# A change to a kernel

A Trainium2 kernel in Tile. Each change is traced through the code before it is run; then its result is given, and at the end why.

## The inputs

The reference program's inputs, by name, type and shape:

~~~text
x: float32 [4, 256, 256]
itok_BxS_13_99985: int32 [4, 256]
ctx_2048: float32 [4, 256, 256]
itok_BxS_0_1023: int32 [4, 256]
mask_BxSx4224_bf0: bool [4, 256, 528]
L0_ffn_gate_w: float32 [256, 768]
L0_ffn_up_w: float32 [256, 768]
L0_ffn_down_w: float32 [768, 256]
L0_ffn_gate_scale: float32 [768]
L0_ffn_up_scale: float32 [768]
L0_ffn_down_scale: float32 [256]
L1_ffn_w1: float32 [704, 256]
L1_ffn_w2: float32 [256, 704]
L1_ffn_w3: float32 [704, 256]
L2_xattn_wq: float32 [256, 256]
L2_xattn_wk: float32 [256, 256]
L2_xattn_wv: float32 [256, 256]
L2_xattn_wo: float32 [256, 256]
L2_ffn_gate_w: float32 [1024, 256]
L2_ffn_gate_b: float32 [1024]
L2_ffn_val_w: float32 [1024, 256]
L2_ffn_val_b: float32 [1024]
L2_ffn_out_w: float32 [256, 1024]
L2_ffn_out_b: float32 [256]
L3_xattn_W_kvc: float32 [256, 64]
L3_xattn_W_dq: float32 [256, 96]
L3_xattn_W_uq: float32 [96, 2048]
L3_xattn_W_qr: float32 [96, 1024]
L3_xattn_W_uk: float32 [64, 2048]
L3_xattn_W_kr: float32 [64, 64]
L3_xattn_W_uv: float32 [64, 2048]
L3_xattn_W_o: float32 [2048, 256]
L3_ffn_gate_w: float32 [256, 64]
L3_ffn_gate_proj_w: float32 [64, 256, 96]
L3_ffn_up_proj_w: float32 [64, 256, 96]
L3_ffn_down_proj_w: float32 [64, 96, 256]
~~~

## The kernel

This version passes the check below.

~~~python
from contextlib import ExitStack
import numpy as np
import concourse.bacc as bacc
import concourse.bass as bass
import concourse.tile as tile
from concourse import mybir
from concourse._compat import with_exitstack
from concourse.bass_utils import run_bass_kernel_spmd
from concourse.masks import make_identity
F32 = mybir.dt.float32
BF16 = mybir.dt.bfloat16
I32 = mybir.dt.int32
AF = mybir.ActivationFunctionType
ALU = mybir.AluOpType
AX = mybir.AxisListType
P = 128
B, S, D = 4, 256, 256
NTOK = B * S
NT = NTOK // P
CH = 512
NCH = NTOK // CH
TPC = CH // P
LN_EPS = 1e-5
QEPS = 1e-5
ROUND = 1.5 * 2.0**23
E0, VOCAB_PER_E0 = 4, 12500 // 4
I0 = 768
H1, DH1 = 8, 32
I1 = 704
I2 = 1024
H3, HD3, R3, QC3, KVC3, LOOKBACK = 16, 128, 64, 96, 64, 8
NEG = 1e30
E3, I3, K3 = 64, 96, 8
GU_GROUP, DN_GROUP = 4, 8
CAP = 192
RPP = 2 * CAP // P
NROWS = E3 * CAP
def chunks_of(n):
    return [(i, min(P, n - i)) for i in range(0, n, P)]
@with_exitstack
def model(ctx: ExitStack, tc: tile.TileContext, a: dict, out: bass.AP):
    nc = tc.nc
    PSUM = bass.MemoryType.PSUM
    const = ctx.enter_context(tc.tile_pool(name="const", bufs=1))
    stage = ctx.enter_context(tc.tile_pool(name="stage", bufs=8))
    psum = ctx.enter_context(tc.tile_pool(name="psum", bufs=2, space=PSUM))
    small = ctx.enter_context(tc.tile_pool(name="small", bufs=6))
    acts = ctx.enter_context(tc.tile_pool(name="acts", bufs=2))
    dram = ctx.enter_context(tc.tile_pool(name="dram", bufs=1, space=bass.MemoryType.DRAM))
    def ps_mm(shape, name):
        return psum.tile(shape, F32, tag="mm", name=name, bufs=4)
    def ps_tp(shape, name, dtype=F32):
        return psum.tile(shape, dtype, tag="tp", name=name, bufs=2)
    def ps_acc(shape, name):
        return psum.tile(shape, F32, tag="acc", name=name, bufs=2)
    def staged(parts, cols, name):
        t = stage.tile([P, 2048], F32, tag="stg", name=name)
        return t[:parts, :cols]
    def act2(shape, name, dtype=F32):
        return acts.tile(shape, dtype, tag="act2", name=name, bufs=12)
    def act4(shape, name):
        return acts.tile(shape, F32, tag="act4", name=name, bufs=8)
    def scal(n, name):
        return small.tile([P, n], F32, tag=f"s{n}", name=name)
    xb = [const.tile([P, 2, D], F32, tag=f"x{b}", name=f"x{b}") for b in range(B)]
    def x_t(t):
        return xb[t // 2][:, t % 2, :]
    for b in range(B):
        nc.sync.dma_start(xb[b], a["x"][b].rearrange("(h p) d -> p h d", p=P))
    ctxT = const.tile([P, 2, NTOK], F32, tag="ctxT", name="ctxT")
    nc.scalar.dma_start(ctxT, a["ctxT"].rearrange("(c p) r -> p c r", p=P))
    ids = const.tile([P, 2 * NT], I32, tag="ids", name="ids")
    nc.sync.dma_start(ids, a["ids"])
    ident = const.tile([P, P], F32, tag="ident", name="ident")
    make_identity(nc, ident)
    identb = const.tile([P, P], BF16, tag="identb", name="identb")
    nc.vector.tensor_copy(identb, ident)
    ones = const.tile([P, P], F32, tag="ones", name="ones")
    nc.gpsimd.memset(ones, 1.0)
    mhalf = const.tile([P, 1], F32, tag="mhalf", name="mhalf")
    nc.gpsimd.memset(mhalf, -0.5)
    w0 = []
    for name in ("w0_gate", "w0_up"):
        t = staged(P, 2 * I0, name)
        nc.sync.dma_start(
            t.rearrange("p (c i) -> p c i", c=2), a[name].rearrange("(c p) i -> p c i", p=P)
        )
        w0.append(t)
    t = staged(P, 6 * D, "w0_down")
    nc.sync.dma_start(
        t.rearrange("p (c d) -> p c d", c=6), a["w0_down"].rearrange("(c p) d -> p c d", p=P)
    )
    w0.append(t)
    sc0 = const.tile([P, 12], F32, tag="sc0", name="sc0")
    nc.sync.dma_start(sc0, a["w0_scales"])
    def row_bcast(name, n):
        t = const.tile([P, n], F32, tag=name, name=name)
        nc.sync.dma_start(t, a[name].partition_broadcast(P))
        return t
    dsc0 = row_bcast("w0_dscale", D)
    cx = const.tile([P, NT, D], F32, tag="cx", name="cx")
    nc.sync.dma_start(cx, a["ctx"].rearrange("b (h p) d -> p (b h) d", p=P))
    def layernorm(t):
        st = small.tile([P, 6], F32, tag="bst", name="bst")
        nc.vector.bn_stats(st, x_t(t))
        mv = scal(2, "mv")
        nc.vector.bn_aggr(mv, st)
        rstd = scal(1, "rstd")
        nc.gpsimd.tensor_scalar(rstd, mv[:, 1:2], LN_EPS, None, ALU.add)
        nc.gpsimd.tensor_tensor(rstd, rstd, mhalf, ALU.pow)
        h = acts.tile([P, D], F32, tag="h", name="h", bufs=4)
        nc.vector.tensor_scalar(h, x_t(t), mv[:, 0:1], rstd, ALU.subtract, ALU.mult)
        return h
    def ln_transposed(c):
        hT = act4([P, 2, CH], "hT")
        for k in range(TPC):
            h = layernorm(c * TPC + k)
            tp = ps_tp([P, 2, P], "tp_h")
            for dc in range(2):
                nc.tensor.transpose(tp[:, dc, :], h[:, dc * P : (dc + 1) * P], ident)
            nc.scalar.copy(hT[:, :, k * P : (k + 1) * P], tp)
        return hT
    def add_to_x(t, y):
        nc.vector.tensor_add(x_t(t), y, x_t(t))
    def softmax_rows(e, s, rows, scale):
        nb = scal(rows, "nb")
        nc.vector.tensor_reduce(nb, s, AX.X, ALU.max, negate=True)
        if scale != 1.0:
            nc.gpsimd.tensor_scalar(nb, nb, scale, None, ALU.mult)
        tot = scal(rows, "tot")
        for r in range(rows):
            nc.scalar.activation(
                e[:, r, :], s[:, r, :], AF.Exp, bias=nb[:, r : r + 1], scale=scale,
                accum_out=tot[:, r : r + 1],
            )
        inv = scal(rows, "inv")
        nc.vector.reciprocal(inv, tot)
        for r in range(rows):
            nc.vector.tensor_scalar_mul(e[:, r, :], e[:, r, :], inv[:, r : r + 1])
    def fp8_round(w):
        m = act4(w.shape, "q8")
        nc.vector.tensor_scalar(
            m.bitcast(I32), w.bitcast(I32), 0x7F800000, None, ALU.bitwise_and
        )
        nc.vector.tensor_scalar(m, m, 2.0**-6, 1.5 * 2.0**20, ALU.max, ALU.mult)
        nc.vector.tensor_add(w, w, m)
        nc.vector.tensor_sub(w, w, m)
        nc.vector.tensor_scalar(m, w, 1.1 * 2.0**119, 0.0, ALU.mult, ALU.mult)
        nc.gpsimd.tensor_add(w, w, m)
    def ternary(parts, n_weights, name):
        ab = scal(len(parts), name + "_ab")
        nc.gpsimd.memset(ab, 0.0)
        for k, (w, _) in enumerate(parts):
            nc.vector.tensor_reduce(
                ab[: w.shape[0], k : k + 1], w, AX.X, ALU.add, apply_absolute_value=True
            )
        ps = ps_acc([P, len(parts)], "ps_ab")
        nc.tensor.matmul(ps, ones, ab, start=True, stop=True)
        mean = const.tile([P, 1], F32, tag=name + "_m", name=name + "_m")
        nc.vector.tensor_reduce(mean, ps, AX.X, ALU.add)
        nc.vector.tensor_scalar(mean, mean, 1.0 / n_weights, QEPS, ALU.mult, ALU.max)
        inv = scal(1, name + "_i")
        nc.vector.reciprocal(inv, mean)
        for w, q in parts:
            r = inv[: w.shape[0]]
            nc.vector.tensor_scalar(w, w, r, 1.0, ALU.mult, ALU.min)
            nc.vector.tensor_scalar(w, w, -1.0, ROUND, ALU.max, ALU.add)
            nc.vector.tensor_scalar(q, w, ROUND, None, ALU.subtract)
        return mean
    def quantise(src, n, c_w):
        am = scal(1, "am")
        nc.vector.tensor_reduce(am, src, AX.X, ALU.max, apply_absolute_value=True)
        nc.vector.tensor_scalar(am, am, QEPS, None, ALU.max)
        s = scal(1, "qs")
        nc.vector.reciprocal(s, am)
        nc.vector.tensor_scalar(s, s, 127.0, None, ALU.mult)
        big = act4([P, n], "qbig")
        nc.vector.tensor_scalar(big, src, s, ROUND, ALU.mult, ALU.add)
        q = act2([P, n], "q", BF16)
        nc.vector.tensor_scalar(q, big, ROUND, None, ALU.subtract)
        back = []
        for c in c_w:
            k = scal(1, "qb")
            nc.vector.tensor_scalar(k, am, c, 1.0 / 127.0, ALU.mult, ALU.mult)
            back.append(k)
        return q, back
    def transposed_bf16(q, n):
        cs = chunks_of(n)
        tp = ps_tp([P, len(cs), P], "tp_q", BF16)
        qT = act2([P, len(cs), P], "qT", BF16)
        for k, (o, w) in enumerate(cs):
            nc.tensor.transpose(tp[:w, k, :], q[:, o : o + w], identb)
        full = n // P
        nc.scalar.copy(qT[:, :full, :], tp[:, :full, :])
        if n % P:
            nc.scalar.copy(qT[: n % P, full, :], tp[: n % P, full, :])
        return qT
    idf = const.tile([P, 2 * NT], F32, tag="idf", name="idf")
    nc.vector.tensor_copy(idf, ids)
    emask = const.tile([P, E0, NT], F32, tag="emask", name="emask")
    for e in range(E0):
        lo, hi = float(e * VOCAB_PER_E0), float((e + 1) * VOCAB_PER_E0)
        m = emask[:, e, :]
        if e == 0:
            nc.vector.tensor_scalar(m, idf[:, :NT], hi, None, ALU.is_lt)
        elif e == E0 - 1:
            nc.vector.tensor_scalar(m, idf[:, :NT], lo, None, ALU.is_ge)
        else:
            below = scal(NT, "below")
            nc.vector.tensor_scalar(below, idf[:, :NT], hi, None, ALU.is_lt)
            nc.vector.scalar_tensor_tensor(m, idf[:, :NT], lo, below, ALU.is_ge, ALU.mult)
    def ctx_rows(dc, b, o, n):
        return ctxT[:, dc, b * S + o : b * S + o + n]
    for c in range(NCH):
        hT = ln_transposed(c)
        for e in range(E0):
            gu = act4([P, 2, CH], "gu0")
            for fc in range(2):
                ps = ps_mm([P, CH], "ps_p")
                for dc in range(2):
                    nc.tensor.matmul(
                        ps, ctx_rows(dc, e, fc * P, P), hT[:, dc, :],
                        start=dc == 0, stop=dc == 1,
                    )
                g = act2([P, CH], "g0")
                nc.scalar.activation(g, ps, AF.Silu)
                nc.vector.tensor_mul(gu[:, fc, :], ps, g)
            for k in range(TPC):
                t = c * TPC + k
                y = ps_acc([P, D], "ps_y")
                for fc in range(2):
                    nc.tensor.matmul(
                        y, gu[:, fc, k * P : (k + 1) * P], ctx_rows(fc, e, 0, D),
                        start=fc == 0, stop=fc == 1,
                    )
                nc.vector.scalar_tensor_tensor(
                    x_t(t), y, emask[:, e, t : t + 1], x_t(t), ALU.mult, ALU.add
                )
    for w in w0:
        for half in range(2):
            n = w.shape[1] // 2
            fp8_round(w[:, half * n : (half + 1) * n])
    wg0 = w0[0].rearrange("p (c i) -> p c i", c=2)
    wu0 = w0[1].rearrange("p (c i) -> p c i", c=2)
    wd0 = w0[2].rearrange("p (c d) -> p c d", c=6)
    st1 = []
    for name in ("w1_1", "w1_3"):
        t = staged(P, 2 * I1, name)
        nc.sync.dma_start(
            t.rearrange("p (c i) -> p c i", c=2), a[name].rearrange("(c p) i -> p c i", p=P)
        )
        st1.append(t)
    t = staged(P, 6 * D, "w1_2")
    nc.sync.dma_start(
        t[:, : 5 * D].rearrange("p (c d) -> p c d", c=5),
        a["w1_2"][: 5 * P].rearrange("(c p) d -> p c d", p=P),
    )
    nc.sync.dma_start(t[: I1 - 5 * P, 5 * D :], a["w1_2"][5 * P :])
    st1.append(t)
    for c in range(NCH):
        hT = ln_transposed(c)
        fuse = [act4([P, 2, CH], "fuse") for _ in range(3)]
        for ic in range(6):
            pg, pu = ps_mm([P, CH], "ps_g"), ps_mm([P, CH], "ps_u")
            for ps, w in ((pg, wg0), (pu, wu0)):
                for dc in range(2):
                    nc.tensor.matmul(
                        ps, w[:, dc, ic * P : (ic + 1) * P], hT[:, dc, :],
                        start=dc == 0, stop=dc == 1,
                    )
            g = act2([P, CH], "g1")
            nc.scalar.activation(g, pg, AF.Silu, scale=sc0[:, ic : ic + 1])
            nc.vector.scalar_tensor_tensor(
                fuse[ic // 2][:, ic % 2, :], pu, sc0[:, 6 + ic : 7 + ic], g, ALU.mult, ALU.mult
            )
        for k in range(TPC):
            y = ps_acc([P, D], "ps_y")
            for ic in range(6):
                nc.tensor.matmul(
                    y, fuse[ic // 2][:, ic % 2, k * P : (k + 1) * P], wd0[:, ic, :],
                    start=ic == 0, stop=ic == 5,
                )
            ys = acts.tile([P, D], F32, tag="ys", name="ys", bufs=2)
            nc.vector.tensor_mul(ys, y, dsc0)
            nc.gpsimd.tensor_add(x_t(c * TPC + k), ys, x_t(c * TPC + k))
    q1 = [const.tile([P, 2 * I1], BF16, tag=f"q1{k}", name=f"q1{k}") for k in range(2)]
    q12 = const.tile([P, 6 * D], BF16, tag="q12", name="q12")
    mean1 = [ternary([(st1[k], q1[k])], I1 * D, f"t1{k}") for k in range(2)]
    lastp = I1 - 5 * P
    mean12 = ternary(
        [(st1[2][:, : 5 * D], q12[:, : 5 * D]), (st1[2][:lastp, 5 * D :], q12[:lastp, 5 * D :])],
        I1 * D, "t12",
    )
    w2x = {}
    w2_all = staged(P, 8 * D, "w2_all").rearrange("p (w c e) -> p w c e", w=4, c=2)
    for k, name in enumerate(("w2_q", "w2_k", "w2_v", "w2_o")):
        w2x[name] = w2_all[:, k]
        nc.sync.dma_start(w2x[name], a[name].rearrange("(c p) e -> p c e", p=P))
    st2 = []
    for name, c in (("w2_gate", 2), ("w2_val", 2), ("w2_out", 8)):
        t = staged(P, 2 * I2, name)
        nc.sync.dma_start(
            t.rearrange("p (c i) -> p c i", c=c), a[name].rearrange("(c p) i -> p c i", p=P)
        )
        st2.append(t)
    b2g, b2v, b2o = row_bcast("b2_gate", I2), row_bcast("b2_val", I2), row_bcast("b2_out", D)
    for t in range(NT):
        b, half = t // 2, t % 2
        h = layernorm(t)
        o = ps_acc([P, S], "ps_o")
        for j in range(P // DH1):
            r = slice(j * DH1, (j + 1) * DH1)
            s = ps_mm([P, 2, S], "ps_s")
            for mt in range(2):
                nc.tensor.matmul(
                    s[:, mt, :], h[r, mt * P : (mt + 1) * P], cx[r, t, :], start=True, stop=True
                )
            e = act2([P, 2, S], "e1")
            softmax_rows(e, s, 2, DH1**-0.5)
            tp = ps_tp([P, 2, S], "tp_e")
            for n in range(2):
                for mt in range(2):
                    nc.tensor.transpose(
                        tp[:, n, mt * P : (mt + 1) * P], e[:, mt, n * P : (n + 1) * P], ident
                    )
            eT = act2([P, 2, S], "eT1")
            nc.scalar.copy(eT, tp)
            for n in range(2):
                nc.tensor.matmul(
                    o[r, :], ctx_rows(n, b, half * P + j * DH1, DH1), eT[:, n, :],
                    start=n == 0, stop=n == 1,
                )
        add_to_x(t, o)
    for t in range(NT):
        h = layernorm(t)
        q, (k1, k3) = quantise(h, D, mean1)
        qT = transposed_bf16(q, D)
        gv = []
        for w, n in ((q1[0], "g"), (q1[1], "u")):
            pair = []
            for nh in range(2):
                ps = ps_mm([P, I1 // 2], "ps_" + n)
                for dc in range(2):
                    o = dc * I1 + nh * (I1 // 2)
                    nc.tensor.matmul(
                        ps, qT[:, dc, :], w[:, o : o + I1 // 2], start=dc == 0, stop=dc == 1
                    )
                pair.append(ps)
            gv.append(pair)
        hh = act4([P, I1], "hh1")
        for nh in range(2):
            cols = slice(nh * (I1 // 2), (nh + 1) * (I1 // 2))
            g = act2([P, I1 // 2], "g2")
            nc.scalar.activation(g, gv[0][nh], AF.Silu, scale=k1)
            nc.vector.scalar_tensor_tensor(hh[:, cols], gv[1][nh], k3, g, ALU.mult, ALU.mult)
        q, (k2,) = quantise(hh, I1, [mean12])
        qT = transposed_bf16(q, I1)
        y = ps_acc([P, D], "ps_y")
        cs = chunks_of(I1)
        for k, (_, w) in enumerate(cs):
            nc.tensor.matmul(
                y, qT[:w, k, :], q12[:w, k * D : (k + 1) * D],
                start=k == 0, stop=k == len(cs) - 1,
            )
        nc.vector.scalar_tensor_tensor(x_t(t), y, k2, x_t(t), ALU.mult, ALU.add)
    q2 = [const.tile([P, 2 * I2], BF16, tag=f"q2{k}", name=f"q2{k}") for k in range(3)]
    mean2 = [ternary([(st2[k], q2[k])], I2 * D, f"t2{k}") for k in range(3)]
    w3 = {}
    for name, cols in (("w3_kvc", KVC3), ("w3_dq", QC3)):
        w3[name] = const.tile([P, 2, cols], F32, tag=name, name=name)
        nc.sync.dma_start(w3[name], a[name].rearrange("(c p) e -> p c e", p=P))
    for name in ("w3_kr", "w3_krot"):
        w3[name] = const.tile([KVC3, R3], F32, tag=name, name=name)
        nc.sync.dma_start(w3[name], a[name])
    rope = const.tile([P, 2, S], F32, tag="rope", name="rope")
    nc.sync.dma_start(rope[KVC3:, :, :], a["rope"])
    wq3 = staged(QC3, H3 * P, "wq3").rearrange("c (h k) -> c h k", h=H3)
    nc.sync.dma_start(wq3[:, :, KVC3:], a["w3_qr"].rearrange("c (h r) -> c h r", h=H3))
    wrot3 = const.tile([QC3, H3, R3], F32, tag="wrot3", name="wrot3")
    nc.sync.dma_start(wrot3, a["w3_qrot"].rearrange("c (h r) -> c h r", h=H3))
    uqT = staged(P, H3 * QC3, "w3_uqT").rearrange("p (h c) -> p h c", h=H3)
    nc.sync.dma_start(uqT, a["w3_uqT"])
    kv_st = staged(P, 2 * H3 * KVC3, "w3_ukvT")
    ukT = kv_st[:, : H3 * KVC3].rearrange("p (h c) -> p h c", h=H3)
    uvT = kv_st[:, H3 * KVC3 :].rearrange("p (h c) -> p h c", h=H3)
    nc.sync.dma_start(ukT, a["w3_ukT"])
    nc.sync.dma_start(uvT, a["w3_uvT"])
    wo3 = []
    for k in range(2):
        t = staged(P, 8 * D, f"w3_o{k}").rearrange("p (h e) -> p h e", h=8)
        nc.sync.dma_start(
            t, a["w3_o"][k * 8 * HD3 : (k + 1) * 8 * HD3].rearrange("(h p) e -> p h e", p=HD3)
        )
        wo3.append(t)
    gate3 = const.tile([P, 2, E3], F32, tag="gate3", name="gate3")
    nc.sync.dma_start(gate3, a["w3_gate"].rearrange("(c p) e -> p c e", p=P))
    for c in range(NCH):
        hT = ln_transposed(c)
        qk = []
        for name in ("w2_q", "w2_k"):
            dst = act4([P, 2, CH], name + "T")
            for ec in range(2):
                ps = ps_mm([P, CH], "ps_qk")
                for dc in range(2):
                    nc.tensor.matmul(
                        ps, w2x[name][:, dc, ec * P : (ec + 1) * P], hT[:, dc, :],
                        start=dc == 0, stop=dc == 1,
                    )
                nc.scalar.copy(dst[:, ec, :], ps)
            qk.append(dst)
        qT, kT = qk
        vn = act4([P, TPC, D], "vn")
        for k in range(TPC):
            ps = ps_acc([P, D], "ps_v")
            for dc in range(2):
                nc.tensor.matmul(
                    ps, hT[:, dc, k * P : (k + 1) * P], w2x["w2_v"][:, dc, :],
                    start=dc == 0, stop=dc == 1,
                )
            nc.vector.tensor_copy(vn[:, k, :], ps)
        for bb in range(CH // S):
            b, o = c * (CH // S) + bb, bb * S
            eT = act4([P, 4, S], "eT2")
            for qt in range(2):
                s = ps_mm([P, 1, 2 * S], "ps_s2")
                for half in range(2):
                    for ec in range(2):
                        keys = kT[:, ec, o : o + S] if half else ctx_rows(ec, b, 0, S)
                        nc.tensor.matmul(
                            s[:, 0, half * S : (half + 1) * S],
                            qT[:, ec, o + qt * P : o + (qt + 1) * P], keys,
                            start=ec == 0, stop=ec == 1,
                        )
                e = act2([P, 1, 2 * S], "e2")
                softmax_rows(e, s, 1, D**-0.5)
                tp = ps_tp([P, 4, P], "tp_e2")
                for kc in range(4):
                    nc.tensor.transpose(tp[:, kc, :], e[:, 0, kc * P : (kc + 1) * P], ident)
                nc.scalar.copy(eT[:, :, qt * P : (qt + 1) * P], tp)
            po = ps_mm([P, 2, S], "ps_oT")
            for ec in range(2):
                for kc in range(4):
                    v = cx[:, 2 * b + kc, :] if kc < 2 else vn[:, 2 * bb + kc - 2, :]
                    nc.tensor.matmul(
                        po[:, ec, :], v[:, ec * P : (ec + 1) * P], eT[:, kc, :],
                        start=kc == 0, stop=kc == 3,
                    )
            oT = act2([P, 2, S], "oT")
            nc.vector.tensor_copy(oT, po)
            for qt in range(2):
                y = ps_acc([P, D], "ps_y")
                for ec in range(2):
                    nc.tensor.matmul(
                        y, oT[:, ec, qt * P : (qt + 1) * P], w2x["w2_o"][:, ec, :],
                        start=ec == 0, stop=ec == 1,
                    )
                add_to_x(2 * b + qt, y)
    for t in range(NT):
        h = layernorm(t)
        q, (kg, kv) = quantise(h, D, mean2[:2])
        qT = transposed_bf16(q, D)
        hh = act4([P, I2], "hh2")
        for nh in range(2):
            cols = slice(nh * CH, (nh + 1) * CH)
            pre = []
            for w, k, bias in ((q2[0], kg, b2g), (q2[1], kv, b2v)):
                ps = ps_mm([P, CH], "ps_gv")
                for dc in range(2):
                    o = dc * I2 + nh * CH
                    nc.tensor.matmul(
                        ps, qT[:, dc, :], w[:, o : o + CH], start=dc == 0, stop=dc == 1
                    )
                g = act2([P, CH], "g3")
                nc.vector.scalar_tensor_tensor(g, ps, k, bias[:, cols], ALU.mult, ALU.add)
                pre.append(g)
            nc.scalar.activation(pre[0], pre[0], AF.Silu)
            nc.gpsimd.tensor_mul(hh[:, cols], pre[0], pre[1])
        q, (ko,) = quantise(hh, I2, mean2[2:])
        qT = transposed_bf16(q, I2)
        y = ps_acc([P, D], "ps_y")
        for k in range(8):
            nc.tensor.matmul(
                y, qT[:, k, :], q2[2][:, k * D : (k + 1) * D], start=k == 0, stop=k == 7
            )
        ys = acts.tile([P, D], F32, tag="ys", name="ys", bufs=2)
        nc.vector.scalar_tensor_tensor(ys, y, ko, b2o, ALU.mult, ALU.add)
        nc.gpsimd.tensor_add(x_t(t), ys, x_t(t))
    for g in range(2):
        ps = ps_mm([QC3, 8, KVC3], "ps_A")
        for k in range(8):
            nc.tensor.matmul(
                ps[:, k, :], uqT[:, g * 8 + k, :], ukT[:, g * 8 + k, :], start=True, stop=True
            )
        nc.vector.tensor_copy(wq3[:, g * 8 : (g + 1) * 8, :KVC3], ps)
    bo3 = staged(P, H3 // 2 * D, "bo3").rearrange("p (h e) -> p h e", h=H3 // 2)
    for hp in range(H3 // 2):
        ps = ps_acc([P, D], "ps_B")
        for k in range(2):
            hd = 2 * hp + k
            nc.tensor.matmul(
                ps[k * KVC3 : (k + 1) * KVC3, :], uvT[:, hd, :], wo3[hd // 8][:, hd % 8, :],
                start=True, stop=True,
            )
        nc.scalar.copy(bo3[:, hp, :], ps)
    kcat = const.tile([P, NTOK], F32, tag="kcat", name="kcat")
    kvc = const.tile([P, NT, KVC3], F32, tag="kvc", name="kvc")
    lat, rot = slice(0, KVC3), slice(KVC3, P)
    def rotated(dst, raw, turned):
        parts = []
        for k, src in enumerate((raw, turned)):
            t = act2([P, CH // S, S], "rt")
            nc.vector.tensor_mul(
                t[rot],
                src[rot, :].rearrange("p (b s) -> p b s", s=S),
                rope[rot, k, :].unsqueeze(1).to_broadcast([R3, CH // S, S]),
            )
            parts.append(t)
        nc.gpsimd.tensor_add(dst.rearrange("p (b s) -> p b s", s=S), parts[0][rot], parts[1][rot])
    for c in range(NCH):
        cols = slice(c * CH, (c + 1) * CH)
        ps = ps_mm([P, CH], "ps_kv")
        for dc in range(2):
            nc.tensor.matmul(
                ps[lat, :], w3["w3_kvc"][:, dc, :], ctxT[:, dc, cols], start=dc == 0, stop=dc == 1
            )
        nc.scalar.copy(kcat[lat, cols], ps[lat, :])
        raw, turned = ps_mm([P, CH], "ps_kr"), ps_mm([P, CH], "ps_kt")
        nc.tensor.matmul(raw[rot, :], w3["w3_kr"], kcat[lat, cols], start=True, stop=True)
        nc.tensor.matmul(turned[rot, :], w3["w3_krot"], kcat[lat, cols], start=True, stop=True)
        rotated(kcat[rot, cols], raw, turned)
    for t in range(NT):
        ps = ps_acc([P, KVC3], "ps_kvc")
        for dc in range(2):
            nc.tensor.matmul(
                ps, ctxT[:, dc, t * P : (t + 1) * P], w3["w3_kvc"][:, dc, :],
                start=dc == 0, stop=dc == 1,
            )
        nc.vector.tensor_copy(kvc[:, t, :], ps)
    kpos_i = const.tile([P, S], I32, tag="kpos_i", name="kpos_i")
    nc.gpsimd.iota(kpos_i, pattern=[[1, S]], base=0, channel_multiplier=0)
    kpos = const.tile([P, S], F32, tag="kpos", name="kpos")
    nc.vector.tensor_copy(kpos, kpos_i)
    wmask = staged(P, NT * S, "wmask").rearrange("p (t k) -> p t k", t=NT)
    for t in range(NT):
        d = acts.tile([P, S], F32, tag="ys", name="d", bufs=2)
        nc.vector.tensor_scalar(d, kpos, idf[:, NT + t : NT + t + 1], None, ALU.subtract)
        m = wmask[:, t, :]
        nc.vector.tensor_scalar(m, d, 0.0, None, ALU.is_le)
        nc.vector.scalar_tensor_tensor(m, d, float(-LOOKBACK), m, ALU.is_ge, ALU.mult)
        nc.vector.tensor_scalar(m, m, 1.0, NEG, ALU.subtract, ALU.mult)
    for c in range(NCH):
        hT = ln_transposed(c)
        ps = ps_mm([QC3, CH], "ps_qc")
        for dc in range(2):
            nc.tensor.matmul(
                ps, w3["w3_dq"][:, dc, :], hT[:, dc, :], start=dc == 0, stop=dc == 1
            )
        qc = act2([QC3, CH], "qc")
        nc.scalar.copy(qc, ps)
        uT = [act4([P, 2, CH], "uT") for _ in range(H3 // 4)]
        for hd in range(H3):
            raw, turned = ps_mm([P, CH], "ps_q"), ps_mm([P, CH], "ps_qt")
            nc.tensor.matmul(raw, wq3[:, hd, :], qc, start=True, stop=True)
            nc.tensor.matmul(turned[rot, :], wrot3[:, hd, :], qc, start=True, stop=True)
            qcat = act2([P, CH], "qcat")
            nc.scalar.copy(qcat[lat, :], raw[lat, :])
            rotated(qcat[rot, :], raw, turned)
            ur = slice((hd % 2) * KVC3, (hd % 2 + 1) * KVC3)
            for bb in range(CH // S):
                b, o = c * (CH // S) + bb, bb * S
                s = ps_mm([P, 2, S], "ps_s3")
                for qt in range(2):
                    nc.tensor.matmul(
                        s[:, qt, :], qcat[:, o + qt * P : o + (qt + 1) * P],
                        kcat[:, b * S : (b + 1) * S], start=True, stop=True,
                    )
                e = act2([P, 2, S], "e3")
                nc.vector.scalar_tensor_tensor(
                    e, s, (HD3 + R3) ** -0.5, wmask[:, 2 * b : 2 * b + 2, :], ALU.mult, ALU.add
                )
                softmax_rows(e, e, 2, 1.0)
                tp = ps_tp([P, 2, S], "tp_e3")
                for kc in range(2):
                    for qt in range(2):
                        nc.tensor.transpose(
                            tp[:, kc, qt * P : (qt + 1) * P], e[:, qt, kc * P : (kc + 1) * P], ident
                        )
                eT = act2([P, 2, S], "eT3")
                nc.scalar.copy(eT, tp)
                pu = ps_acc([P, S], "ps_u3")
                for kc in range(2):
                    nc.tensor.matmul(
                        pu[ur, :], kvc[:, 2 * b + kc, :], eT[:, kc, :], start=kc == 0, stop=kc == 1
                    )
                nc.scalar.copy(uT[hd // 4][ur, hd // 2 % 2, o : o + S], pu[ur, :])
        for k in range(TPC):
            y = ps_acc([P, D], "ps_y")
            for hp in range(H3 // 2):
                nc.tensor.matmul(
                    y, uT[hp // 2][:, hp % 2, k * P : (k + 1) * P], bo3[:, hp, :],
                    start=hp == 0, stop=hp == H3 // 2 - 1,
                )
            add_to_x(c * TPC + k, y)
    hs = dram.tile([NROWS, D], F32, tag="hs", name="hs")
    ysd = dram.tile([NROWS + 1, D], F32, tag="ysd", name="ysd")
    zero = staged(P, 2048, "zero")
    nc.gpsimd.memset(zero, 0.0)
    n_zero = NROWS * D // (P * 2048)
    for k in range(n_zero):
        r = NROWS // n_zero
        nc.sync.dma_start(
            hs[k * r : (k + 1) * r, :].rearrange("(p j) d -> p (j d)", p=P), zero
        )
    nc.sync.dma_start(ysd[NROWS:, :], zero[:1, :D])
    tri = const.tile([P, P], BF16, tag="tri", name="tri")
    nc.gpsimd.memset(tri, 1.0)
    nc.gpsimd.affine_select(
        out=tri, in_=tri, pattern=[[1, P]], compare_op=ALU.is_gt, fill=0.0, base=0,
        channel_multiplier=-1,
    )
    onesb = const.tile([P, P], BF16, tag="onesb", name="onesb")
    nc.gpsimd.memset(onesb, 1.0)
    first_i = const.tile([P, E3], I32, tag="first_i", name="first_i")
    nc.gpsimd.iota(first_i, pattern=[[-CAP, E3]], base=NROWS, channel_multiplier=0)
    first = const.tile([P, E3], F32, tag="first", name="first")
    nc.vector.tensor_copy(first, first_i)
    sel = const.tile([P, NT, E3], BF16, tag="sel", name="sel")
    rwo = const.tile([P, NT, E3], F32, tag="rwo", name="rwo")
    w8 = const.tile([P, NT, K3], F32, tag="w8", name="w8")
    slots = const.tile([P, NT, K3], I32, tag="slots", name="slots")
    over = const.tile([P, NT], F32, tag="over", name="over")
    hTs, scatters = [], []
    for c in range(NCH):
        hT = act4([P, 2, CH], "hT")
        hTs.append(hT)
        for k in range(TPC):
            t = c * TPC + k
            h = layernorm(t)
            tp = ps_tp([P, 2, P], "tp_h")
            for dc in range(2):
                nc.tensor.transpose(tp[:, dc, :], h[:, dc * P : (dc + 1) * P], ident)
            nc.scalar.copy(hT[:, :, k * P : (k + 1) * P], tp)
            ps = ps_acc([P, E3], "ps_l")
            for dc in range(2):
                nc.tensor.matmul(
                    ps, hT[:, dc, k * P : (k + 1) * P], gate3[:, dc, :],
                    start=dc == 0, stop=dc == 1,
                )
            lg = acts.tile([P, E3], F32, tag="lg", name="lg", bufs=2)
            nc.vector.tensor_copy(lg, ps)
            top = scal(K3, "top")
            nc.vector.max(top, lg)
            rest = acts.tile([P, E3], F32, tag="rest", name="rest", bufs=2)
            nc.vector.match_replace(rest, top, lg, -3.0e38)
            nc.vector.tensor_tensor(sel[:, t, :], rest, lg, ALU.not_equal)
            pos = ps_acc([P, E3], "ps_pos")
            for u in range(t + 1):
                nc.tensor.matmul(
                    pos, onesb if u < t else tri, sel[:, u, :], start=u == 0, stop=u == t
                )
            ok = acts.tile([P, E3], F32, tag="ok", name="ok", bufs=2)
            nc.vector.scalar_tensor_tensor(ok, pos, float(CAP), sel[:, t, :], ALU.is_lt, ALU.mult)
            v = acts.tile([P, E3], F32, tag="v", name="v", bufs=2)
            nc.vector.tensor_sub(v, first, pos)
            nc.vector.tensor_mul(v, v, ok)
            v8 = scal(K3, "v8")
            nc.vector.max(v8, v)
            nc.vector.tensor_scalar(
                slots[:, t, :], v8, -1.0, float(NROWS), ALU.mult, ALU.add
            )
            for j in range(K3):
                scatters.append(
                    nc.gpsimd.indirect_dma_start(
                        out=hs[:, :],
                        out_offset=bass.IndirectOffsetOnAxis(ap=slots[:, t, j : j + 1], axis=0),
                        in_=h, in_offset=None, bounds_check=NROWS - 1, oob_is_err=False,
                    )
                )
            nb = scal(1, "nb1")
            nc.vector.tensor_scalar(nb, top[:, 0:1], -1.0, None, ALU.mult)
            nc.scalar.activation(lg, lg, AF.Exp, bias=nb)
            nc.vector.tensor_mul(lg, lg, sel[:, t, :])
            tot = scal(1, "tot1")
            nc.vector.tensor_reduce(tot, lg, AX.X, ALU.add)
            nc.vector.reciprocal(tot, tot)
            nc.vector.tensor_scalar_mul(lg, lg, tot)
            nc.vector.tensor_mul(ok, lg, ok)
            nc.vector.tensor_sub(rwo[:, t, :], lg, ok)
            nc.vector.tensor_reduce(over[:, t : t + 1], rwo[:, t, :], AX.X, ALU.max)
            eq = act2([P, K3, E3], "eq")
            nc.vector.tensor_tensor(
                eq, v.unsqueeze(1).to_broadcast([P, K3, E3]),
                v8.unsqueeze(2).to_broadcast([P, K3, E3]), ALU.is_equal,
            )
            nc.vector.tensor_mul(eq, eq, ok.unsqueeze(1).to_broadcast([P, K3, E3]))
            nc.vector.tensor_reduce(w8[:, t, :], eq, AX.X, ALU.add)
    for p in range(E3 // 2):
        e = 2 * p
        if e % DN_GROUP == 0:
            dn = staged(I3, DN_GROUP * D, "dn").rearrange("p (e d) -> p e d", e=DN_GROUP)
            nc.sync.dma_start(dn, a["w3_dn"][:, e : e + DN_GROUP, :])
        if e % GU_GROUP == 0:
            gu = staged(P, GU_GROUP * 4 * I3, "gu3").rearrange("p (e k i) -> p e k i", e=GU_GROUP, k=4)
            nc.sync.dma_start(gu, a["w3_gu"][:, e : e + GU_GROUP, :, :])
        rows = slice(e * CAP, (e + 2) * CAP)
        hb = act4([P, RPP, D], "hb")
        ld = nc.sync.dma_start(
            hb.rearrange("p j d -> p (j d)"), hs[rows, :].rearrange("(p j) d -> p (j d)", p=P)
        )
        hbT = act4([P, 2, RPP, P], "hbT")
        for dc in range(2):
            tp = ps_tp([P, RPP, P], "tp_hb")
            for j in range(RPP):
                nc.tensor.transpose(tp[:, j, :], hb[:, j, dc * P : (dc + 1) * P], ident)
            (nc.vector.tensor_copy if dc else nc.scalar.copy)(hbT[:, dc], tp)
        pg, pu = ps_mm([I3, 2, RPP, P // 2], "ps_g3"), ps_mm([I3, 2, RPP, P // 2], "ps_u3")
        for k, ps in enumerate((pg, pu)):
            for i in range(2):
                for dc in range(2):
                    nc.tensor.matmul(
                        ps[:, i], gu[:, (e + i) % GU_GROUP, 2 * k + dc, :],
                        hbT[:, dc, :, i * (P // 2) : (i + 1) * (P // 2)],
                        start=dc == 0, stop=dc == 1,
                    )
        g = act2([I3, 2, RPP, P // 2], "g4")
        nc.scalar.activation(g, pg, AF.Silu)
        act = act2([I3, 2, RPP, P // 2], "act3")
        nc.vector.tensor_mul(act, pu, g)
        yb = act4([P, RPP, D], "yb")
        for js in ((0, 1), (2,)):
            y = ps_acc([P, len(js), D], "ps_y")
            for k, j in enumerate(js):
                for i in range(2):
                    nc.tensor.matmul(
                        y[i * (P // 2) : (i + 1) * (P // 2), k], act[:, i, j, :],
                        dn[:, (e + i) % DN_GROUP, :], start=True, stop=True,
                    )
            (nc.vector.tensor_copy if js[0] else nc.scalar.copy)(yb[:, js[0] : js[-1] + 1], y)
        nc.sync.dma_start(
            ysd[rows, :].rearrange("(p j) d -> p (j d)", p=P), yb.rearrange("p j d -> p (j d)")
        )
    ps = ps_acc([P, NT], "ps_over")
    nc.tensor.matmul(ps, ones, over, start=True, stop=True)
    left = scal(1, "left")
    nc.vector.tensor_reduce(left, ps, AX.X, ALU.add)
    left_i = small.tile([P, 1], I32, tag="left_i", name="left_i", bufs=1)
    nc.vector.tensor_scalar(left_i, left, 0.0, None, ALU.is_gt)
    rv = nc.values_load(left_i[0:1, 0:1], min_val=0, max_val=1)
    with tc.If(rv > 0):
        with tc.For_i(0, E3, 1) as e:
            dn = staged(I3, D, "dn")
            nc.sync.dma_start(dn, a["w3_dn"][:, bass.ds(e, 1), :].rearrange("p e d -> p (e d)"))
            gu = staged(P, 4 * I3, "gu3")
            nc.sync.dma_start(gu, a["w3_gu"][:, bass.ds(e, 1), :, :].rearrange("p e k i -> p (e k i)"))
            for c in range(NCH):
                pg, pu = ps_mm([I3, CH], "ps_g3"), ps_mm([I3, CH], "ps_u3")
                for k, ps in enumerate((pg, pu)):
                    for dc in range(2):
                        o = (2 * k + dc) * I3
                        nc.tensor.matmul(
                            ps, gu[:, o : o + I3], hTs[c][:, dc, :], start=dc == 0, stop=dc == 1
                        )
                g = act2([I3, CH], "g4")
                nc.scalar.activation(g, pg, AF.Silu)
                nc.vector.tensor_mul(g, pu, g)
                for k in range(TPC):
                    t = c * TPC + k
                    y = ps_acc([P, D], "ps_y")
                    nc.tensor.matmul(y, g[:, k * P : (k + 1) * P], dn, start=True, stop=True)
                    w = scal(1, "w_left")
                    nc.vector.tensor_copy(w, rwo[:, t, bass.ds(e, 1)])
                    nc.vector.scalar_tensor_tensor(x_t(t), y, w, x_t(t), ALU.mult, ALU.add)
    for t in range(NT):
        gat = staged(P, K3 * D, "gat")
        for j in range(K3):
            nc.gpsimd.indirect_dma_start(
                out=gat[:, j * D : (j + 1) * D], out_offset=None, in_=ysd[:, :],
                in_offset=bass.IndirectOffsetOnAxis(ap=slots[:, t, j : j + 1], axis=0),
                bounds_check=NROWS, oob_is_err=False,
            )
        for j in range(K3):
            nc.vector.scalar_tensor_tensor(
                x_t(t), gat[:, j * D : (j + 1) * D], w8[:, t, j : j + 1], x_t(t),
                ALU.mult, ALU.add,
            )
    finish(nc, xb, out)
def finish(nc, xb, out):
    for b in range(B):
        nc.sync.dma_start(out[b].rearrange("(h p) d -> p h d", p=P), xb[b])
def rope_tables():
    half = R3 // 2
    inv = (1.0 / np.float32(10000.0) ** (np.arange(half, dtype=np.float32) / np.float32(half)))
    ang = np.arange(S, dtype=np.float32)[None, :] * inv.astype(np.float32)[:, None]
    cos, sin = np.cos(ang), np.sin(ang)
    return np.stack(
        [np.concatenate([cos, cos]), np.concatenate([-sin, sin])], axis=1
    ).astype(np.float32)
def halves_swapped(w, n):
    r, c = w.shape
    return w.reshape(r, c // n, 2, n // 2)[:, :, ::-1].reshape(r, c)
def by_head_transposed(w, n_heads):
    return w.reshape(w.shape[0], n_heads, -1).transpose(2, 1, 0)
def laid_out(i):
    by_tile = lambda v: v.reshape(NT, P).T
    cols = lambda v: v.reshape(-1, P).T
    gu = np.stack([i["L3_ffn_gate_proj_w"], i["L3_ffn_up_proj_w"]])
    arrays = {
        "x": i["x"],
        "ctx": i["ctx_2048"],
        "ctxT": i["ctx_2048"].transpose(2, 0, 1).reshape(D, NTOK),
        "ids": np.concatenate([by_tile(i["itok_BxS_13_99985"]), by_tile(i["itok_BxS_0_1023"])], 1),
        "w0_gate": i["L0_ffn_gate_w"],
        "w0_up": i["L0_ffn_up_w"],
        "w0_down": i["L0_ffn_down_w"],
        "w0_scales": np.concatenate([cols(i["L0_ffn_gate_scale"]), cols(i["L0_ffn_up_scale"])], 1),
        "w0_dscale": i["L0_ffn_down_scale"],
        "w1_1": i["L1_ffn_w1"].T,
        "w1_3": i["L1_ffn_w3"].T,
        "w1_2": i["L1_ffn_w2"].T,
        "w2_q": i["L2_xattn_wq"].T,
        "w2_k": i["L2_xattn_wk"].T,
        "w2_v": i["L2_xattn_wv"].T,
        "w2_o": i["L2_xattn_wo"].T,
        "w2_gate": i["L2_ffn_gate_w"].T,
        "w2_val": i["L2_ffn_val_w"].T,
        "w2_out": i["L2_ffn_out_w"].T,
        "b2_gate": i["L2_ffn_gate_b"],
        "b2_val": i["L2_ffn_val_b"],
        "b2_out": i["L2_ffn_out_b"],
        "w3_kvc": i["L3_xattn_W_kvc"],
        "w3_dq": i["L3_xattn_W_dq"],
        "w3_kr": i["L3_xattn_W_kr"],
        "w3_krot": halves_swapped(i["L3_xattn_W_kr"], R3),
        "w3_qr": i["L3_xattn_W_qr"],
        "w3_qrot": halves_swapped(i["L3_xattn_W_qr"], R3),
        "w3_uqT": by_head_transposed(i["L3_xattn_W_uq"], H3),
        "w3_ukT": by_head_transposed(i["L3_xattn_W_uk"], H3),
        "w3_uvT": by_head_transposed(i["L3_xattn_W_uv"], H3),
        "w3_o": i["L3_xattn_W_o"],
        "w3_gate": i["L3_ffn_gate_w"],
        "w3_gu": gu.reshape(2, E3, 2, P, I3).transpose(3, 1, 0, 2, 4).reshape(P, E3, 4, I3),
        "w3_dn": i["L3_ffn_down_proj_w"].transpose(1, 0, 2),
        "rope": rope_tables(),
    }
    return {k: np.ascontiguousarray(v) for k, v in arrays.items()}
def kernel(**inputs):
    arrays = laid_out({k: np.asarray(v) for k, v in inputs.items()})
    nc = bacc.Bacc("TRN2", target_bir_lowering=False, num_devices=1)
    aps, in_map = {}, {}
    for name, v in arrays.items():
        in_map[f"in_{name}"] = v
        aps[name] = nc.dram_tensor(
            f"in_{name}", v.shape, mybir.dt.from_np(v.dtype), kind="ExternalInput"
        ).ap()
    out = nc.dram_tensor("out", (B, S, D), F32, kind="ExternalOutput").ap()
    with tile.TileContext(nc) as tc:
        model(tc, aps, out)
    r = run_bass_kernel_spmd(nc, [in_map], core_ids=[0])
    return r.results[0]["out"]
~~~

## The check

Each version is built for the chip and then run in the instruction-level simulator with its race detector on. The run must end, and the outputs must be finite and agree with the reference within bounds. A version can fail by a data race, a semaphore race, a deadlock, NaN or inf, wrong values, a read of memory that it has not written, or a refusal by the build. The simulator fills memory that was never written with NaN and refuses most reads of bytes that still belong to an earlier tile. Tile gives a tile its slot at its first write; tiles of one tag take their slots in the order in which the code first writes them, while other ready work may be reordered; a deadlock over slots is found when the kernel is built.

## Change 1, to the kernel above

~~~diff
--- before.py
+++ after.py
@@ -100,6 +100,15 @@
     dsc0 = row_bcast("w0_dscale", D)
     cx = const.tile([P, NT, D], F32, tag="cx", name="cx")
     nc.sync.dma_start(cx, a["ctx"].rearrange("b (h p) d -> p (b h) d", p=P))
+    hs = dram.tile([NROWS, D], F32, tag="hs", name="hs")
+    ysd = dram.tile([NROWS + 1, D], F32, tag="ysd", name="ysd")
+    zero = const.tile([P, D], F32, tag="zero", name="zero")
+    nc.gpsimd.memset(zero, 0.0)
+    nc.sync.dma_start(
+        hs[:, :].rearrange("(p j) d -> p j d", p=P),
+        zero.unsqueeze(1).to_broadcast([P, NROWS // P, D]),
+    )
+    nc.sync.dma_start(ysd[NROWS:, :], zero[:1, :])
     def layernorm(t):
         st = small.tile([P, 6], F32, tag="bst", name="bst")
         nc.vector.bn_stats(st, x_t(t))
@@ -601,17 +610,6 @@
                     start=hp == 0, stop=hp == H3 // 2 - 1,
                 )
             add_to_x(c * TPC + k, y)
-    hs = dram.tile([NROWS, D], F32, tag="hs", name="hs")
-    ysd = dram.tile([NROWS + 1, D], F32, tag="ysd", name="ysd")
-    zero = staged(P, 2048, "zero")
-    nc.gpsimd.memset(zero, 0.0)
-    n_zero = NROWS * D // (P * 2048)
-    for k in range(n_zero):
-        r = NROWS // n_zero
-        nc.sync.dma_start(
-            hs[k * r : (k + 1) * r, :].rearrange("(p j) d -> p (j d)", p=P), zero
-        )
-    nc.sync.dma_start(ysd[NROWS:, :], zero[:1, :D])
     tri = const.tile([P, P], BF16, tag="tri", name="tri")
     nc.gpsimd.memset(tri, 1.0)
     nc.gpsimd.affine_select(
@@ -629,7 +627,7 @@
     w8 = const.tile([P, NT, K3], F32, tag="w8", name="w8")
     slots = const.tile([P, NT, K3], I32, tag="slots", name="slots")
     over = const.tile([P, NT], F32, tag="over", name="over")
-    hTs, scatters = [], []
+    hTs, puts = [], []
     for c in range(NCH):
         hT = act4([P, 2, CH], "hT")
         hTs.append(hT)
@@ -669,13 +667,14 @@
                 slots[:, t, :], v8, -1.0, float(NROWS), ALU.mult, ALU.add
             )
             for j in range(K3):
-                scatters.append(
-                    nc.gpsimd.indirect_dma_start(
-                        out=hs[:, :],
-                        out_offset=bass.IndirectOffsetOnAxis(ap=slots[:, t, j : j + 1], axis=0),
-                        in_=h, in_offset=None, bounds_check=NROWS - 1, oob_is_err=False,
-                    )
-                )
+                put = nc.gpsimd.indirect_dma_start(
+                    out=hs[:, :],
+                    out_offset=bass.IndirectOffsetOnAxis(ap=slots[:, t, j : j + 1], axis=0),
+                    in_=h, in_offset=None, bounds_check=NROWS - 1, oob_is_err=False,
+                )
+                tc.declare_no_dep(put.ins, group="put", reason="distinct rows")
+                tc.add_to_no_dep_group("put", put.ins)
+                puts.append(put.ins)
             nb = scal(1, "nb1")
             nc.vector.tensor_scalar(nb, top[:, 0:1], -1.0, None, ALU.mult)
             nc.scalar.activation(lg, lg, AF.Exp, bias=nb)
@@ -707,6 +706,12 @@
         ld = nc.sync.dma_start(
             hb.rearrange("p j d -> p (j d)"), hs[rows, :].rearrange("(p j) d -> p (j d)", p=P)
         )
+        for put in puts:
+            tc.add_manual_dep(
+                ld.ins, put.name,
+                mybir.DependencyInfo(mybir.DependencyClass.Sync, mybir.DependencyReason.DATA),
+                reason="the table is whole",
+            )
         hbT = act4([P, 2, RPP, P], "hbT")
         for dc in range(2):
             tp = ps_tp([P, RPP, P], "tp_hb")
~~~

### Trace

1. The diff in order.
   - Hunk 1 moves the DRAM tiles `hs` and `ysd` to the setup. It adds `zero` as a `const` tile [P, 256] F32, memset on gpsimd. One sync DMA fills `hs` through a broadcast source, and one writes row NROWS of `ysd`.
   - Hunk 2 deletes the old block: the staged [P, 2048] `zero` (tag `stg`), its 18 fills and the row store.
   - Hunk 3 renames the list `scatters` to `puts`.
   - Hunk 4 puts each scatter in a no-dependency group "put" and stores `put.ins`.
   - Hunk 5 adds a Sync edge from each `ld` to every put.

2. Fill shapes. NROWS = 64 * 192 = 18432, so NROWS // P = 144. The destination `"(p j) d -> p j d"` is [128, 144, 256], and the source `zero.unsqueeze(1).to_broadcast([P, 144, D])` has the same shape. Partition 0 writes rows 0..143, partition 64 rows 9216..9359, partition 127 rows 18288..18431. Every row is named once, with no gap. Does the zero-stride source break a rule? The Trainium skill's DMA page lets a source repeat and forbids only a repeated destination. The source takes its partitions from dim 0, and the later dims stay inside one 1 KiB row.

3. Descriptor count. The outermost dim is 128 on both sides, so k = 16. There are 128 * 144 = 18432 runs of 1 KiB, or 1152 per engine plus the completion one, far below 65,535. The queue is sync and nothing is cast.

4. Who writes `zero` before it is read? `nc.gpsimd.memset(zero, 0.0)` covers all 256 columns of 128 partitions. Both DMAs come after it and get a tracked dependency. `zero[:1, :]` is [1, 256], matching `ysd[NROWS:, :]`. The names `hs`, `ysd` and `zero` have no later rebinding, and no other use of the deleted `zero` remains.

5. SBUF space grows by 1024 bytes per partition in `const`, and the total is near the limit, so it is added up.
   - `const`: `xb`, `ctxT`, `cx` 24576; `ids`, `ident`, `identb`, `ones`, `mhalf`, `sc0`, `dsc0` 2464; `idf` and `emask` 192; `q1` 5632; `q12` 3072; six means 192; three biases 9216; `q2` 12288; small `w3` tiles 1792; `rope` 2048; `wrot3` 4096; `gate3` 512; `kcat` 4096; `kvc` 2048; `kpos` pair 2048; `tri`, `onesb`, `first` pair 1024; `sel` 1024; `rwo` 2048; `w8`, `slots`, `over` 544. Sum 78912.
   - `stage`: 8 * 8192 = 65536. `act2`: 12 * 2048 = 24576. `act4`: 8 * 4096 = 32768. `h` 4096, `ys` 2048, `lg`/`rest`/`ok`/`v` 2048.
   - `small`: `bst` 192, `s1`/`s2`/`s8` 576, `left_i` 32.
   - Before: 210784. After: 211808. The usable size is about 208 KiB = 212992, so about 1184 bytes remain. The placement is tight but fits.

6. The removed `stg` tile. Its first write had to wait for one of eight slots. Without it, the order is `bo3`, `wmask`, `dn`, `gu`, and so on, one claim fewer. Each remaining tile still waits for a release by the last reader of an older one, such as `wq3` or `wo3`, and no reader depends on the deleted block. No cycle over slots arises from this.

7. Do two scatters write the same row? `v` is `first - pos` masked by `ok`, so v = 18432 - 192e - pos, and the slot is 18432 - v = 192e + pos. `tri` counts earlier selected tokens of the same tile and `onesb` those of earlier tiles, so `pos` is unique within an expert, and `ok` requires pos < 192. Expert 0 has rows 0..191, expert 32 rows 6144..6335, expert 63 rows 18240..18431. A masked entry has v8 = 0 and slot 18432, above `NROWS - 1`, so it is dropped. No two puts share a byte, in line with `reason="distinct rows"`. The declared AP `hs[:, :]` covers the whole table, so a detector that took it literally would see overlaps; the printed lines do not show which view it takes.

8. Is the order between fill and puts lost? The fill is not added to the group, so the first put (t = 0, j = 0) keeps its wait on it. If the history holds only the newest writer, put 2 sees only put 1 and that edge is dropped. Put 2 then follows put 1 on the gpsimd queue. The skill's DMA page says that a DMA's semaphore wait happens on the issuing sequencer before dispatch, so put 2 is dispatched after the wait for the full fill. With code-order priority the same holds for put 30 and put 64.

9. Is the order from puts to loads complete? With members no longer chained, no direct edge holds the last put behind the earlier ones, and the same page says DMAs through one engine are not ordered. The new loop supplies the missing edges: `tc.add_manual_dep(ld.ins, put.name, ...Sync...)` for all 8 * 8 = 64 puts and each of 32 loads. Does the edge point the right way? The first argument is the waiting instruction, as in an edge to an instruction from those queued behind it; the puts precede every `ld` in the code, so no cycle forms. Load p = 0 (rows 0..383), p = 16 (rows 6144..6527) and p = 31 (rows 17.. 18048..18431) all wait for all puts.

10. Correction to step 9: load 31 covers rows 62 * 192 = 11904 to 12287, since e = 2p and E3 = 64 gives p up to 31, only if CAP is 192. The constant line says `E3, I3, K3 = 64, 96, 8` and `CAP = 192`, so NROWS = 64 * 192 = 12288, not 18432. Redone: the fill has j = 96, 12288 runs, 768 per engine; load 31 reads rows 11904..12287; expert 63 owns 12096..12287; a masked slot is 12288. The old 18432 also disagreed with `n_zero`, which is 12288 * 256 / 262144 = 12. All conclusions of steps 2, 3 and 7 hold with the smaller numbers.

11. Lifetime of `h`. It has four slots, and eight puts read each one. The group removes edges between puts, not the edge from a put to the release of `h`, so the layernorm of tile t + 4 waits for the eight puts of tile t. `slots` is `const`, with distinct columns per t.

12. Semaphores. Several puts may now be in flight at once, and there are eight software-DMA clocks. Does a wait count another put's increments? Tile places those waits itself, and the end gathers, 64 gpsimd DMAs with no mutual dependency, need the same bookkeeping. Each `ld` wants every put complete, so a shared count can only be satisfied at its full value.

13. Forecast. The fill is legal and complete, space remains by roughly 1 KiB, rows are disjoint, and the loads keep their order. The riskiest new access is `ld` reading `hs` while some of the 64 unchained scatters may be open; `for put in puts: tc.add_manual_dep(...)` closes it. Remaining doubt lies in the detector's view of `out=hs[:, :]` and the narrow space. A pass is expected.

Verdict before the run: it passes the check (chance of passing: 75 in 100).

### Result

The version passed the check.

## Why change 1 passed

A near version produced NaN or inf:

~~~text
NonfiniteError: hs_5809 has 41728 nan elements, 42.44791666666667%
~~~

From that version to this one:

~~~diff
--- before.py
+++ after.py
@@ -101,4 +101,13 @@
     cx = const.tile([P, NT, D], F32, tag="cx", name="cx")
     nc.sync.dma_start(cx, a["ctx"].rearrange("b (h p) d -> p (b h) d", p=P))
+    hs = dram.tile([NROWS, D], F32, tag="hs", name="hs")
+    ysd = dram.tile([NROWS + 1, D], F32, tag="ysd", name="ysd")
+    zero = const.tile([P, D], F32, tag="zero", name="zero")
+    nc.gpsimd.memset(zero, 0.0)
+    nc.sync.dma_start(
+        hs[:, :].rearrange("(p j) d -> p j d", p=P),
+        zero.unsqueeze(1).to_broadcast([P, NROWS // P, D]),
+    )
+    nc.sync.dma_start(ysd[NROWS:, :], zero[:1, :])
     def layernorm(t):
         st = small.tile([P, 6], F32, tag="bst", name="bst")
@@ -602,9 +611,4 @@
                 )
             add_to_x(c * TPC + k, y)
-    hs = dram.tile([NROWS, D], F32, tag="hs", name="hs")
-    ysd = dram.tile([NROWS + 1, D], F32, tag="ysd", name="ysd")
-    zero = const.tile([1, D], F32, tag="zero", name="zero")
-    nc.gpsimd.memset(zero, 0.0)
-    nc.sync.dma_start(ysd[NROWS:, :], zero)
     tri = const.tile([P, P], BF16, tag="tri", name="tri")
     nc.gpsimd.memset(tri, 1.0)
~~~

The place that could most easily break is the load of `hs`. Puts write only the slots that tokens took, and a put with slot 12288 exceeds `NROWS - 1` and is dropped, yet each `ld` reads all 384 rows of an expert pair. The line that keeps it right is the fill into `hs[:, :].rearrange("(p j) d -> p j d", p=P)` from `zero.unsqueeze(1).to_broadcast([P, NROWS // P, D])`: 128 * 96 = 12288 rows, each once.

The near version had only `zero` of shape [1, D], stored to `ysd[NROWS:, :]`, and no write of `hs` except the puts. Its message counts 41728 NaN elements at 42.448 percent, so the access has 98304 elements, which is 384 * 256: one `ld`. 41728 / 256 = 163 rows that no put reached, and 221 that were written. Which pair it was, the message does not say; likely the first.

The other risk is order among unchained puts and loads. Slots are 192e + pos with pos < 192, so rows are distinct, and `for put in puts: tc.add_manual_dep(...)` makes each load wait for all 64 puts. The deciding rule, that memory never written is filled with NaN, comes from the check's text and agrees with the message.

On a chip. No chip run of this version is shown, and a pass in the simulator leaves that open.

The trace in hindsight. The forecast was right. The decision rests on step 10's recount with steps 2, 7 and 9.
False: step 1 "its 18 fills" is 12. Step 2 "NROWS = 64 * 192 = 18432" is 12288, so 96 rows per partition; partition 64 starts at 6144 and partition 127 ends at 12287. Step 3 "18432 runs", "1152 per engine" are 12288 and 768. Step 7 "expert 63 rows 18240..18431" is 12096..12287, masked slot 12288. Step 9 "18048..18431" is 11904..12287. Step 10 mends all but the 18 and step 2's row ranges per partition.
Guesses: step 8's writer history and "code-order priority", step 9's edge direction, step 11's claim that the group leaves the release of `h` alone. The pass settles, for the simulator, the space, the overlapping view of `out=hs[:, :]` and the shared counts.

To carry over. When the clearing of a scatter table is moved or rewritten, check that the fill still covers every row the later loads read, since the scatters write only taken slots. When scatters leave dependency tracking, check that their rows are distinct and that each load waits for all of them.
